# A change to a kernel

A Trainium2 kernel in raw Bass. Each change is traced through the code before it is run; then its result is given, and at the end why.

## The inputs

The reference program's inputs, by name, type and shape:

~~~text
x: float32 [16, 128, 256]
ctx_1024: float32 [16, 128, 256]
fside_BxS2_0: float32 [16, 128]
g_xattn: float32 [1]
g_ffn: float32 [1]
L0_xattn_Wq: float32 [256, 256]
L0_xattn_bq: float32 [256]
L0_xattn_Wk: float32 [256, 256]
L0_xattn_bk: float32 [256]
L0_xattn_Wv: float32 [256, 256]
L0_xattn_bv: float32 [256]
L0_xattn_Wo: float32 [256, 256]
L0_xattn_bo: float32 [256]
L0_xattn_alpha_pos: float32 [16]
L0_xattn_alpha_neg: float32 [16]
L0_xattn_gamma: float32 []
L0_xattn_delta: float32 []
L0_ffn_gate_w: float32 [256, 8]
L0_ffn_gate_b: float32 [8]
L0_ffn_w1: float32 [8, 256, 1024]
L0_ffn_b1: float32 [8, 1024]
L0_ffn_w2: float32 [8, 1024, 256]
L0_ffn_b2: float32 [8, 256]
L0_ffn_ws1: float32 [256, 1024]
L0_ffn_bs1: float32 [1024]
L0_ffn_ws2: float32 [1024, 256]
L0_ffn_bs2: float32 [256]
~~~

## The kernel

This version passes the check below. Parts that the changes do not touch are left out, as marked.

~~~python
import concourse.bass as bass
from concourse import mybir
from contextlib import ExitStack
P = 128
B, T, D = 16, 128, 256
H, HD = 16, 16
E, HID = 8, 1024
N = B * T
DC = D // P
HC = HID // P
R = 4
HR = H // R
PAIRS = B // 2
TOPK = 2
TR = 128
TH = TR // P
UPS = 2
UC = HC // UPS
TILES = N * TOPK // TR + E - 1
GROUPS = N // 512
# ... lines 21 to 23 left out
WS = 2 * 2 * DC * HID
# ... lines 25 to 27 left out
EARLY = 4
PIECES = 4 * (1 + E)
NOW = 4 * EARLY
DEEP = 3
Q4 = B // 4
# ... lines 33 to 47 stand in the diff
C_TOK = C_IOTA + E
# ... lines 49 to 53 left out
C_N = C_SECOND + 1
# ... lines 55 to 57 left out
K_GW = K_B1 + E * HC
K_N = K_GW + DC * E
V_AP, V_AN, V_GAMMA, V_DELTA, V_GX, V_GF = 0, H, 2 * H, 2 * H + 1, 2 * H + 2, 2 * H + 3
V_GB = 2 * H + 4
V_BS2 = V_GB + E
V_N = V_BS2 + D
def head(r, j):
    return 8 * (j // 2) + 2 * r + j % 2
def build(nc, x, ctxT, frac, wproj, brow, consts, cols, rows, b2, wts, xs_dram, out):
    fp32, bf16 = mybir.dt.float32, mybir.dt.bfloat16
    i32, u32 = mybir.dt.int32, mybir.dt.uint32
    ALU, ACT, AX = mybir.AluOpType, mybir.ActivationFunctionType, mybir.AxisListType
    with ExitStack() as ctx:
        def sb(name, shape, dt=fp32):
            return ctx.enter_context(nc.sbuf_tensor(name, shape, dt))
        def sem(name):
            return ctx.enter_context(nc.semaphore(name))
        W = sb("W", [P, (1 + E) * WS], bf16)
        xres = sb("xres", [P, (B - 4 + E) * D])
        xT2 = sb("xT2", [P, 2 * DC * N], bf16)
        stage = sb("stage", [P, 2 * HID])
        hbuf = sb("hbuf", [P, DEEP, 512])
        hsplit = sb("hsplit", [P, DEEP, 2, 512], bf16)
        cst = sb("cst", [P, C_N])
        col = sb("col", [P, K_N])
        row = sb("row", [P, V_N])
        upb = sb("upb", [P, P], bf16)
        oneb = sb("oneb", [P, P], bf16)
        gwhl = sb("gwhl", [P, 2, DC, E], bf16)
        ident = cst[:, C_ID:C_ID + P]
        top = [EARLY * WS]
        def under(n, dt=fp32):
            size = n * (2 if dt == fp32 else 1)
            at = top[0]
            top[0] += size
            assert top[0] <= (1 + E) * WS
            v = W[:, at:at + size]
            return v.bitcast(fp32) if dt == fp32 else v
# ... lines 96 to 106 left out
        on = under(D)
        oT = under(2 * DC * T, bf16)
# ... lines 109 to 114 stand in the diff
        pTh = [pt_all[:, 2 * i * HR * T:(2 * i + 1) * HR * T] for i in range(2)]
        pTl = [pt_all[:, (2 * i + 1) * HR * T:(2 * i + 2) * HR * T] for i in range(2)]
        late = W[:, (EARLY - 1) * WS:EARLY * WS].bitcast(fp32)
# ... lines 118 to 136 left out
        def kz_at(part, e, c):
            at = ((part * 2 + e) * DC + c) * N
# ... lines 139 to 144 stand in the diff
        xsT = [xres[:, 2 * GD + k * DC * TR:2 * GD + (k + 1) * DC * TR].bitcast(bf16) for k in range(2)]
        b2f = xres[:, 3 * GD:3 * GD + E * D]
        hs = [xT2[:, k * 2 * HC * TR:(k + 1) * 2 * HC * TR] for k in range(2)]
        st6 = sb("st6", [P, B, 6])
        mv1 = sb("mv1", [P, B, 2])
        mv2 = sb("mv2", [P, B, 2])
        rstd1 = sb("rstd1", [P, B])
        rstd2 = sb("rstd2", [P, B])
# ... lines 153 to 161 left out
        aph = sb("aph", [P, H], bf16)
# ... lines 163 to 173 stand in the diff
        ixf = sb("ixf", [P, B, TOPK])
        wt = sb("wt", [P, B, TOPK])
        wid = sb("wid", [P, B, TOPK, 2])
        ed = sb("ed", [P, B])
        meta = sb("meta", [P, TILES * TH, 2])
        posf = sb("posf", [P, TOPK, B])
        posu = sb("posu", [P, TOPK, B], u32)
# ... lines 181 to 186 stand in the diff
        idu = sb("idu", [P, 2, TH], u32)
        padt = hbuf[:].rearrange("p a n -> p (a n)")[:, 0:TH * ROW].rearrange("p (k d) -> p k d", k=TH)
        bank = [ctx.enter_context(nc.psum_tensor(f"bank{k}", [P, 512], fp32)) for k in range(8)]
        psS, psT, psO, psM = bank[0:4], bank[4:6], bank[6], bank[7]
        ld_cst, ld_row, ld_col, ld_b2 = sem("ld_cst"), sem("ld_row"), sem("ld_col"), sem("ld_b2")
# ... lines 192 to 197 left out
        pad_ready, pad_written = sem("pad_ready"), sem("pad_written")
# ... lines 199 to 212 left out
        o_ready, oT_ps, oT_hi, oT_lo, y_ps, x1_ready = (sem("o_ready"), sem("oT_ps"), sem("oT_hi"), sem("oT_lo"),
                                                        sem("y_ps"), sem("x1_ready"))
        dve_own, pool_own = sem("dve_own"), sem("pool_own")
        ln2_stat, ln2_rstd = sem("ln2_stat"), sem("ln2_rstd")
        xh2_ready, x2T_ps, x2_hi, x2_lo, gate_ps = (sem("xh2_ready"), sem("x2T_ps"), sem("x2_hi"),
                                                    sem("x2_lo"), sem("gate_ps"))
        wd_ready, we_ready, sel_ready, rank_ps, routed = (sem("wd_ready"), sem("we_ready"), sem("sel_ready"),
                                                        sem("rank_ps"), sem("routed"))
        pay_ready = sem("pay_ready")
        dispatched = [sem(f"dispatched{k}") for k in range(4)]
        su_ps, sg_ready, sd_used, acc_ready = sem("su_ps"), sem("sg_ready"), sem("sd_used"), sem("acc_ready")
        sh_ready = [sem("sh_pool"), sem("sh_dve")]
        ranks_read = sem("ranks_read")
# ... lines 226 to 232 left out
        rs_done, st_done, sh_hi, h_hi, acc_half = (sem("rs_done"), sem("st_done"),
                                                          sem("sh_hi"), sem("h_hi"), sem("acc_half"))
        passed = {}
        def wait_alone(eng, name, s, value):
            if name not in passed:
# ... lines 238 to 252 stand in the diff
            else:
                eng.wait_ge(sh_ready[1], m - POOL_SPLITS + 1)
        def piece_converted(eng, m):
            if m in VECTOR_PIECES:
                eng.wait_ge(converted_v, m - VECTOR_PIECES[0] + 1)
            else:
                eng.wait_ge(converted, m + 1 - (len(VECTOR_PIECES) if m > VECTOR_PIECES[0] else 0))
# ... lines 260 to 265 left out
        def _(sp):
# ... lines 267 to 281 left out
            def load_piece(i, k):
                m = 2 * i + k
                if m >= 2:
                    piece_converted(sp, m - 2)
                sp.dma_start(stage[:, k * HID:(k + 1) * HID], wts[m * P:(m + 1) * P, :]).then_inc(ld_st[k], 16)
            def write_pads(j, n):
                for k in range(TH):
                    sp.dma_start(xs_dram.rearrange("(j k p) d -> k p j d", k=TH, p=P)[k][:, j:j + n, :],
                                 padt[:, k:k + 1, :].to_broadcast([P, n, ROW])).then_inc(pad_written, 16)
# ... lines 291 to 313 left out
            sp.wait_ge(pad_ready, 1)
            for b in range(2, B):
                if b + 2 < B:
# ... lines 317 to 335 stand in the diff
            def load_tile(j, par):
                if not first(j, 2):
                    sp.wait_ge(xsT_ps, j - 1)
                sp.dma_start(xs[par].rearrange("p (t d) -> p t d", d=D),
                             xs_dram[bass.ds(j * TR, TR), 0:D].rearrange("(t p) d -> p t d", p=P)).then_inc(xs_in[par], 16)
# ... lines 341 to 355 stand in the diff
        @block.gpsimd
        def _(pool):
            own = [0]
            def link(ins):
                own[0] += 1
                ins.then_inc(pool_own, 1)
                pool.wait_ge(pool_own, own[0])
            def inverse_deviation(rstd, mv, lo, hi):
                link(nc.gpsimd.tensor_scalar(rstd[:, lo:hi], mv[:, lo:hi, 1], EPS, None, ALU.add))
                return nc.gpsimd.tensor_tensor(rstd[:, lo:hi], rstd[:, lo:hi], mhalf[:, lo:hi], ALU.pow)
# ... lines 366 to 370 left out
            def context_low(g):
# ... lines 372 to 374 left out
                nc.gpsimd.tensor_tensor(ctb[g % 2][:, DC * T4:2 * DC * T4], ctf[g % 2], ctb[g % 2][:, 0:DC * T4],
                                        ALU.subtract).then_inc(ct_lo, 1)
            def deviation4(g):
                pool.wait_ge(ln1_stat, 4 * (g + 1))
# ... lines 379 to 384 stand in the diff
                fq = fr[b % 4].rearrange("p (o t) -> p o t", o=1).to_broadcast([P, 4, T])
# ... lines 386 to 388 left out
                nc.gpsimd.tensor_scalar(dx, dx, cst[:, C_FLOOR:C_FLOOR + 1], cst[:, C_CEIL:C_CEIL + 1], ALU.max, ALU.min).then_inc(d_clipped, 1)
# ... lines 390 to 394 left out
            def piece_low(i, k):
                hi = W[:, bass.ds(piece_at(i, k), HID)]
                lo = W[:, bass.ds(piece_at(i, k) + DC * HID, HID)]
                pool.wait_ge(conv_hi, 2 * i + k + 1)
                nc.gpsimd.tensor_tensor(lo, stage[:, k * HID:(k + 1) * HID], hi, ALU.subtract).then_inc(converted, 1)
# ... lines 400 to 421 left out
            nc.gpsimd.tensor_scalar(bs2t, row[:, V_BS2:V_BS2 + D], tgf[:, 0:1], None, ALU.mult).then_inc(setup_pool, 1)
            for b in range(B):
                if b + 1 < B:
# ... lines 425 to 445 stand in the diff
                pool.wait_ge(pay_ready, b + 1)
                for k in range(TOPK):
# ... lines 448 to 456 stand in the diff
                wait_alone(pool, "pool", y_ready, j + 1)
                for t in range(TH):
                    if t == 0 and not first(j):
                        for k in range(TH):
                            wait_alone(pool, "pool", added[k], 16 * j)
# ... lines 462 to 470 stand in the diff
            for t in range(TH):
                pool.wait_ge(added[t], 16 * TILES)
        @block.scalar
        def _(act):
# ... lines 475 to 504 left out
            def piece_high(i, k):
                act.wait_ge(ld_st[k], 16 * i + 16)
                nc.scalar.activation(W[:, piece_at(i, k):piece_at(i, k) + HID], stage[:, k * HID:(k + 1) * HID], ACT.Copy).then_inc(conv_hi, 1)
            def exponent(n):
                act.wait_ge(sub_ps, n + 1)
                nc.scalar.activation(sc[n % R], psS[n % R][:], ACT.Exp).then_inc(probs, 1)
            def probs_high(n):
                act.wait_ge(pt_ps, n + 1)
                nc.scalar.activation(pTh[n % 2], psT[n % 2][:], ACT.Copy).then_inc(pt_hi, 1)
            def peaks_moved(u):
                act.wait_ge(mT_ps, u + 1)
                nc.scalar.activation(mts[u % 2][0:4 * HR, :], psS[2 * ((u + 1) % 2)][0:4 * HR, 0:T], ACT.Copy).then_inc(mT_ready, 1)
            def outputs_high(b):
                act.wait_ge(oT_ps, b + 1)
                if b:
                    act.wait_ge(y_ps, b)
                nc.scalar.activation(oT[:, 0:DC * T], psM[:, 0:DC * T], ACT.Copy).then_inc(oT_hi, 1)
            def norm4(g):
# ... lines 523 to 525 left out
                for s in range(4):
                    b = 4 * g + s
# ... lines 528 to 533 stand in the diff
                    act.wait_ge(d_ready, b)
                nc.scalar.activation(dtop, dx, ACT.Copy, scale=cst[:, C_LOW:C_LOW + 1]).then_inc(d_top, 1)
# ... lines 536 to 539 left out
            nc.scalar.activation(tgx[:], row[:, V_GX:V_GX + 1], ACT.Tanh).then_inc(setup_act, 1)
            nc.scalar.activation(tgf[:], row[:, V_GF:V_GF + 1], ACT.Tanh).then_inc(setup_act, 1)
# ... lines 542 to 567 left out
            for u in range(2 * B):
# ... lines 569 to 573 left out
                probs_high(2 * u)
# ... lines 575 to 620 stand in the diff
            def high_tile(j, par):
# ... lines 622 to 624 left out
                nc.scalar.activation(xsT[par][:, 0:DC * TR], bank[6 + par][:, 0:DC * TR], ACT.Copy).then_inc(xs_hi, 1)
# ... lines 626 to 635 left out
            def body(j, par, more):
# ... lines 637 to 647 stand in the diff
            own = [0]
            def link(ins):
                own[0] += 1
                ins.then_inc(dve_own, 1)
                dve.wait_ge(dve_own, own[0])
# ... lines 653 to 696 left out
            def output(b):
                dve.wait_ge(pv, R * b + R)
                if b:
                    dve.wait_ge(oT_ps, b)
                po = psO[:, 0:H * VW].rearrange("p (h d) -> p h d", d=VW)
                nc.vector.reciprocal(rs[:].rearrange("p (h o) -> p h o", o=1), po[:, :, HD:VW]).then_inc(rs_done, 1)
                dve.wait_ge(rs_done, b + 1)
                nc.vector.tensor_tensor(on.rearrange("p (h d) -> p h d", d=HD), po[:, :, 0:HD],
                                        rs[:].rearrange("p (h o) -> p h o", o=1).to_broadcast([P, H, HD]), ALU.mult).then_inc(o_ready, 1)
            def outputs_low(b):
                dve.wait_ge(oT_hi, b + 1)
                nc.vector.tensor_tensor(oT[:, DC * T:2 * DC * T], psM[:, 0:DC * T], oT[:, 0:DC * T], ALU.subtract).then_inc(oT_lo, 1)
            def residual(b):
# ... lines 710 to 721 stand in the diff
                    peaks(u + 1)
                if u % 2 == 0 and b >= 1:
                    output(b - 1)
                probs_low(2 * u)
# ... lines 726 to 735 stand in the diff
                link(nc.vector.tensor_scalar(apn[:, 1, :], row[:, V_AN:V_AN + H], cst[:, C_NEG:C_NEG + 1], row[:, V_DELTA:V_DELTA + 1],
                                             ALU.mult, ALU.mult))
# ... lines 738 to 780 left out
            dve.wait_ge(setup_act, 2)
# ... lines 782 to 867 stand in the diff
            for k in range(TOPK):
# ... lines 869 to 871 left out
            dve.wait_ge(we_ready, 1)
# ... lines 873 to 906 left out
            for c in range(HC * GROUPS - POOL_SPLITS):
                m = POOL_SPLITS + c
                dve.wait_ge(sh_hi, m + 1)
                nc.vector.tensor_tensor(hsplit[:, m % DEEP, 1, :], hbuf[:, m % DEEP, :], hsplit[:, m % DEEP, 0, :],
                                        ALU.subtract).then_inc(sh_ready[1], 1)
                if m in ROWS_AT:
                    payload(4 + ROWS_AT.index(m))
                if m in LOWS_AT:
                    q = VECTOR_PIECES[LOWS_AT.index(m)]
                    at = piece_at(q // 2, q % 2)
                    dve.wait_ge(conv_hi, q + 1)
                    nc.vector.tensor_tensor(W[:, at + DC * HID:at + (DC + 1) * HID], stage[:, q % 2 * HID:(q % 2 + 1) * HID],
# ... lines 919 to 925 stand in the diff
                if not first(j, 2):
                    dve.wait_ge(g_ready, UPS * (j - 1))
                nc.vector.tensor_copy(b1t[:, par, :], col[:, bass.ds(K_B1 + e * HC, HC)]).then_inc(b1_ready, 1)
# ... lines 929 to 934 left out
            def split_tile(j, par):
                for q in range(UPS):
# ... lines 937 to 939 left out
                    hi = hs[par][:, UC * q * TR:UC * (q + 1) * TR]
# ... lines 941 to 961 left out
            def body(j, par, more):
                if more:
                    bias_tile(j + 1, 1 - par)
                split_tile(j, par)
                if more == 2:
                    low_tile(j + 2, par)
                if not first(j):
                    weigh(j - 1, 1 - par)
# ... lines 970 to 978 left out
        def _(pe):
            def mm(o, a, b, start, stop, **kw):
                return nc.tensor.matmul(o, a, b, start=start, stop=stop, **kw)
# ... lines 982 to 1069 left out
            def weigh_values(n):
# ... lines 1071 to 1074 left out
                for j in range(HR):
                    h = head(r, j)
                    for k, (ppart, vpart) in enumerate(PARTS):
                        p = (pTl if ppart else pTh)[n % 2]
                        ins = mm(psO[:, h * VW:(h + 1) * VW], p[:, j * T:(j + 1) * T], v_at(vpart)[:, b, h, :],
                                 r == 0 and j == 0 and k == 0, k == 2, skip_group_check=True)
# ... lines 1081 to 1088 stand in the diff
            def project_o(b):
# ... lines 1090 to 1100 stand in the diff
                if g:
# ... lines 1102 to 1111 left out
            for u in range(2 * B):
# ... lines 1113 to 1117 left out
                if u % 2 == 0 and b >= 2:
# ... lines 1119 to 1124 stand in the diff
                turn_probs(2 * u + 1)
                if u + 2 < 2 * B:
                    scores(u + 2)
# ... lines 1128 to 1161 stand in the diff
                return W[:, bass.ds(base + (W2L if part else W2H) + j * D, D)]
# ... lines 1163 to 1174 left out
            def shared_up(m):
                g, j = m // HC, m % HC
                if m >= DEEP:
                    pe.wait_ge(sg_ready, m - DEEP + 1)
                n = 0
# ... lines 1180 to 1186 stand in the diff
                g, j = m // HC, m % HC
                split_ready(pe, m)
                if j == 0 and g == 1:
                    pe.wait_ge(ranks_read, 1)
# ... lines 1191 to 1200 left out
            def turn_tile(j, par):
                pe.wait_ge(xs_in[par], 16 * (j // 2) + 16 if isinstance(j, int) else 8 * (j - par) + 16)
# ... lines 1203 to 1208 left out
                ins.then_inc(xsT_ps, 1)
# ... lines 1210 to 1229 stand in the diff
            held = pe.alloc_register("held_base")
# ... lines 1231 to 1247 left out
            def down_part(j, par, base, q):
# ... lines 1249 to 1256 left out
                for c in range(UC * q, UC * (q + 1)):
                    for hpart, wpart in ((0, 0), (1, 0), (0, 1)):
                        at = (hpart * HC + c) * TR
# ... lines 1260 to 1263 left out
            def body(j, par, more):
                if not first(j):
                    down_base = pe.snap(held, min_val=2 * WS, max_val=E * 2 * WS, guaranteed_mod_val=0, out_of_modulus=2 * WS)
                up_base = base_of(j)
                pe.reg_mov(held, up_base)
                for q in range(UPS):
                    up_part(j, par, up_base, q)
                if more == 2:
                    turn_tile(j + 2, par)
# ... lines 1273 to 1283 stand in the diff
def kernel(**inputs):
# ... lines 1285 to 1332 left out
~~~

## The check

Each version is built for the chip and then run in the instruction-level simulator with its race detector on. The run must end, and the outputs must be finite and agree with the reference within bounds. A version can fail by a data race, a semaphore race, a deadlock, NaN or inf, wrong values, a read of memory that it has not written, or a refusal by the build. The simulator fills memory that was never written with NaN and refuses most reads of bytes that still belong to an earlier tile.

## Change 1, to the kernel above

~~~diff
--- before.py
+++ after.py
@@ -33,15 +33,18 @@
 T4 = 4 * T
 VW = HD + 1
 KB = 32
-PAD_TILES = (TILES - 1) // (PAIRS - 1)
-PADS = 16 * TH * (PAIRS + 1)
-POOL_PIECES_AT = (1, 3, 4, 6, 7)
-VECTOR_PIECES = range(PIECES - 12, PIECES - 4)
-HIGHS_AT = (10, 11, 13, 15, 18, 20, 22, 23)
-LOWS_AT = (11, 12, 14, 16, 19, 21, 23, 24)
-LAST_HIGHS_AT = (28, 30)
+PAD_TILES = -(-TILES // (PAIRS - 1))
+PADS = 16 * TH * PAIRS
+POOL_PIECES_AT = (4, 5, 6, 7)
+VECTOR_PIECES = range(NOW + 4, PIECES - 4)
+HIGHS_AT = (10, 11, 13, 14, 16, 17, 19, 20, 22, 24, 26, 28)
+LOWS_AT = (11, 12, 14, 15, 17, 18, 20, 21, 23, 25, 27, 29)
 ROWS_AT = (10, 11, 12, 13, 14, 15, 16, 18, 19, 20, 21, 22)
-POOL_SPLITS = HC
+POOL_SPLITS = 10
+RANKS_AT = 6
+UP_BANKS = (0, 1, 6)
+EARLY_TOKENS = B - 4
+LATE_TILES = (N * TOPK - N) // TR
 C_ID, C_UP = 0, P
 C_EVEN, C_ODD = 2 * P, 2 * P + 1
 C_IOTA = 2 * P + 2
@@ -109,6 +112,8 @@
         sc_all = under(R * HR * T)
         pt_all = under(3 * 2 * DC * D, bf16)
         wo_b = under(2 * DC * D, bf16)
+        xh2 = under(D)
+        lg = under(B * E).rearrange("p (b e) -> p b e", e=E)
         sc = [sc_all[:, r * HR * T:(r + 1) * HR * T] for r in range(R)]
         xh = sc_all[:, 0:4 * D]
         brst = sc_all[:, 4 * D:8 * D]
@@ -139,6 +144,14 @@
             return kz[:, at:at + N]
         def v_at(part):
             return v17[:, part * B * H * VW:(part + 1) * B * H * VW].rearrange("p (b h d) -> p b h d", b=B, h=H)
+        def x2_at(part, b):
+            return xT2[:, part * DC * N:(part + 1) * DC * N].rearrange("p (c n) -> p c n", c=DC)[:, :, b * T:(b + 1) * T]
+        def x2_ps(b):
+            if b < B - 3:
+                y = bank[7][:, D:2 * D]
+            else:
+                y = bank[4][:, 0:D] if b != B - 2 else bank[4][:, D:2 * D]
+            return y.rearrange("p (c t) -> p c t", c=DC)
         GD = 4 * D
         xs = [xres[:, k * TH * D:(k + 1) * TH * D] for k in range(2)]
         ysb = [[xres[:, GD + (TH * k + t) * D:GD + (TH * k + t + 1) * D] for t in range(TH)] for k in range(2)]
@@ -163,11 +176,11 @@
         idb = sb("idb", [P, P], bf16)
         bs2t = row[:, V_BS2:V_BS2 + D]
         top = [E * WS]
-        lg, mx8, ix8f, oh0, oh1, ca0, ca1, offs = (
-            under(B * E).rearrange("p (b e) -> p b e", e=E) for k in range(8))
+        mx8, ix8f, oh0, oh1, ca0, ca1, offs = (
+            under(B * E).rearrange("p (b e) -> p b e", e=E) for k in range(7))
         ix8 = ix8f.bitcast(u32)
         oh, ca = [oh0, oh1], [ca0, ca1]
-        rank = under(2 * B * E).rearrange("p (k b e) -> p k b e", k=2, e=E)
+        upto, shares = (under(E * E).rearrange("p (e f) -> p e f", f=E) for k in range(2))
         tcmp = under(TILES * E).rearrange("p (j e) -> p j e", e=E)
         selm = under(B * E, bf16).rearrange("p (b e) -> p b e", e=E)
         pay = under(4 * TOPK * ROW).rearrange("p (n k d) -> p n k d", n=4, k=TOPK)
@@ -181,6 +194,7 @@
         place = sb("place", [P, 4, TOPK], u32)
         te_i = sb("te_i", [P, E], i32)
         te = [sb(f"te{k}", [P, E]) for k in range(3)]
+        nmr2 = sb("nmr2", [P, B])
         tef = sb("tef", [P, TILES])
         tei = sb("tei", [P, TILES], i32)
         b1t = sb("b1t", [P, 2, HC])
@@ -238,15 +252,19 @@
                 passed[name] = sem(f"passed_{name}")
             eng.wait_ge(s, value)
             eng.sem_inc(passed[name], 1)
-        def tiles(eng, body):
-            body(0, 0, 2)
-            body(1, 1, 2)
-            with eng.Fori(1, TILES // 2 - 1) as i:
+        def tiles(eng, body, late=None):
+            for j in range(4):
+                body(j, j % 2, 2)
+            with eng.Fori(2, LATE_TILES // 2) as i:
+                body(2 * i, 0, 2)
+                body(2 * i + 1, 1, 2)
+            if late:
+                late()
+            with eng.Fori(LATE_TILES // 2, TILES // 2 - 1) as i:
                 body(2 * i, 0, 2)
                 body(2 * i + 1, 1, 2)
             for j in range(TILES - 3, TILES):
                 body(j, j % 2, min(2, TILES - 1 - j))
-        LN2 = ((0, B - 4), (B - 4, B))
         def split_ready(eng, m):
             if m < POOL_SPLITS:
                 eng.wait_ge(sh_ready[0], m + 1)
@@ -317,19 +335,22 @@
                     load_frac(b + 2)
                 load_piece(b // 2, b % 2)
                 if b % 2:
-                    write_pads((b // 2 - 1) * PAD_TILES, PAD_TILES)
-            write_pads((B // 2 - 1) * PAD_TILES, TILES - (B // 2 - 1) * PAD_TILES)
+                    at = (b // 2 - 1) * PAD_TILES
+                    write_pads(at, min(PAD_TILES, TILES - at))
             for k in range(TH):
                 sp.dma_start(out[N + k * P:N + (k + 1) * P, :], padt[:, 0, 0:D]).then_inc(pad_written, 16)
-            for i in range(NOW // 2, PIECES // 2 - 1):
-                load_piece(i, 0)
-                load_piece(i, 1)
             def store_group(g):
                 sp.wait_ge(acc_ready, g + 1)
                 sp.dma_start(out[g * 512:(g + 1) * 512, :].rearrange("(t p) d -> p t d", p=P),
                              xres[:, g * GD:(g + 1) * GD].rearrange("p (t d) -> p t d", d=D)).then_inc(out_written[g], 16)
+            def load_pieces(lo, hi):
+                for m in range(lo, hi):
+                    load_piece(m // 2, m % 2)
+            load_pieces(NOW, NOW + 7)
             store_group(0)
+            load_pieces(NOW + 7, NOW + 11)
             store_group(1)
+            load_pieces(NOW + 11, PIECES - 4)
             for k in range(4):
                 sp.wait_ge(dispatched[k], 16 * TOPK * B // 4)
             sp.wait_ge(out_written[0], 16)
@@ -341,15 +362,18 @@
             load_tile(0, 0)
             load_tile(1, 1)
             sp.dma_start(meta[:], xs_dram.rearrange("(j p) d -> p j d", p=P)[:, :, D:ROW]).then_inc(meta_in, 16)
-            load_piece(PIECES // 2 - 1, 0)
             store_group(2)
             load_tile(2, 0)
-            load_piece(PIECES // 2 - 1, 1)
             load_tile(3, 1)
             store_group(3)
             sp.wait_ge(out_written[3], 16)
             sp.dma_start(b2f, b2.to_broadcast([P, E * D])).then_inc(ld_b2, 16)
-            with sp.Fori(2, TILES // 2) as i:
+            load_pieces(PIECES - 4, PIECES - 2)
+            load_tile(4, 0)
+            load_piece(PIECES // 2 - 1, 0)
+            load_tile(5, 1)
+            load_piece(PIECES // 2 - 1, 1)
+            with sp.Fori(3, TILES // 2) as i:
                 load_tile(2 * i, 0)
                 load_tile(2 * i + 1, 1)
             load_tile(TILES - 1, 0)
@@ -379,6 +403,11 @@
                 link(inverse_deviation(rstd1, mv1, 4 * g, 4 * g + 4))
                 link(nc.gpsimd.tensor_tensor(nmr[:, 4 * g:4 * g + 4], mv1[:, 4 * g:4 * g + 4, 0], rstd1[:, 4 * g:4 * g + 4], ALU.mult))
                 nc.gpsimd.tensor_scalar(nmr[:, 4 * g:4 * g + 4], nmr[:, 4 * g:4 * g + 4], -1.0, None, ALU.mult).then_inc(ln1_rstd, 1)
+            def deviation2(b):
+                pool.wait_ge(ln2_stat, b + 1)
+                link(inverse_deviation(rstd2, mv2, b, b + 1))
+                link(nc.gpsimd.tensor_tensor(nmr2[:, b:b + 1], mv2[:, b:b + 1, 0], rstd2[:, b:b + 1], ALU.mult))
+                nc.gpsimd.tensor_scalar(nmr2[:, b:b + 1], nmr2[:, b:b + 1], -1.0, None, ALU.mult).then_inc(ln2_rstd, 1)
             def clip(b):
                 pool.wait_ge(ld_fr[b % 4], 16 * (b // 4 + 1))
                 fk = col[:, K_FK + 4 * b:K_FK + 4 * b + 4].rearrange("p (k o) -> p k o", o=1).to_broadcast([P, 4, T])
@@ -425,21 +454,18 @@
                     split_difference(b + 1)
                 if b + 2 < B:
                     clip(b + 2)
-                if b < B - 1:
-                    piece_low(b // 2, b % 2)
-            for lo, hi in LN2:
-                pool.wait_ge(ln2_stat, hi)
-                inverse_deviation(rstd2, mv2, lo, hi).then_inc(ln2_rstd, 1)
-                if lo == 0:
-                    piece_low(B // 2 - 1, 1)
-            for m in range(NOW, NOW + 3):
-                piece_low(m // 2, m % 2)
+                piece_low(b // 2, b % 2)
+                if b >= 2:
+                    deviation2(b - 2)
+            deviation2(B - 2)
             for m in range(POOL_SPLITS):
+                if m == 2:
+                    deviation2(B - 1)
                 pool.wait_ge(sh_hi, m + 1)
                 nc.gpsimd.tensor_tensor(hsplit[:, m % DEEP, 1, :], hbuf[:, m % DEEP, :], hsplit[:, m % DEEP, 0, :],
                                         ALU.subtract).then_inc(sh_ready[0], 1)
                 if m in POOL_PIECES_AT:
-                    q = NOW + 3 + POOL_PIECES_AT.index(m)
+                    q = NOW + POOL_PIECES_AT.index(m)
                     piece_low(q // 2, q % 2)
             pool.wait_ge(pad_written, PADS)
             for b in range(B):
@@ -448,9 +474,6 @@
                     nc.gpsimd.indirect_dma_start(
                         xs_dram, bass.IndirectOffsetOnAxis(place[:, b % 4, k:k + 1], axis=0),
                         pay[:, b % 4, k, :], None).then_inc(dispatched[b % 4], 16)
-            for i in range(PIECES // 2 - 2, PIECES // 2):
-                for k in range(2):
-                    piece_low(i, k)
             for g in range(GROUPS):
                 pool.wait_ge(out_written[g], 16)
             def add_tile(j, par):
@@ -462,9 +485,10 @@
                     nc.gpsimd.indirect_dma_start(
                         out, bass.IndirectOffsetOnAxis(idu[:, par, t:t + 1], axis=0),
                         ysb[par][t], None, compute_op=ALU.add).then_inc(added[t], 16)
-            add_tile(0, 0)
-            add_tile(1, 1)
-            with pool.Fori(1, TILES // 2) as i:
+            for j in range(4):
+                piece_low((PIECES - 4 + j) // 2, j % 2)
+                add_tile(j, j % 2)
+            with pool.Fori(2, TILES // 2) as i:
                 add_tile(2 * i, 0)
                 add_tile(2 * i + 1, 1)
             add_tile(TILES - 1, 0)
@@ -528,6 +552,15 @@
                     ins = nc.scalar.activation(xh[:, s * D:(s + 1) * D], xres[:, b * D:(b + 1) * D], ACT.Identity,
                                                scale=rstd1[:, b:b + 1], bias=nmr[:, b:b + 1])
                 ins.then_inc(xh_ready, 1)
+            def norm2(b):
+                act.wait_ge(ln2_rstd, b + 1)
+                if b:
+                    act.wait_ge(x2T_ps, b)
+                nc.scalar.activation(xh2, xres[:, b * D:(b + 1) * D], ACT.Identity,
+                                     scale=rstd2[:, b:b + 1], bias=nmr2[:, b:b + 1]).then_inc(xh2_ready, 1)
+            def inputs2_high(b):
+                act.wait_ge(x2T_ps, b + 1)
+                nc.scalar.activation(x2_at(0, b), x2_ps(b), ACT.Copy).then_inc(x2_hi, 1)
             def top_part(b):
                 act.wait_ge(d_clipped, b + 1)
                 if b:
@@ -575,46 +608,47 @@
                 probs_high(2 * u + 1)
                 if u % 2 == 0:
                     piece_high(b // 2, b % 2)
+                    if b >= 3:
+                        norm2(b - 3)
                 else:
                     if b + 2 < B:
                         top_part(b + 2)
                     if b >= 1:
                         outputs_high(b - 1)
-            def high2(i, k):
-                act.wait_ge(x2T_ps, i + 1)
-                nc.scalar.activation(xT2[:, 0:DC * N].rearrange("p (c n) -> p c n", c=DC)[:, :, bass.ds(i * 2 * T, 2 * T)],
-                                     bank[k][:].rearrange("p (c t) -> p c t", c=DC), ACT.Copy).then_inc(x2_hi, 1)
-            for i in range(PAIRS):
-                if i == 1:
+                    if b >= 3:
+                        inputs2_high(b - 3)
+            norm2(B - 3)
+            act.wait_ge(pad_written, PADS)
+            def last_tokens(m):
+                if m == 0:
                     outputs_high(B - 1)
-                high2(i, i % 3)
-                if i == 4:
-                    act.wait_ge(x1_ready, B)
-                if i in (4, 5, PAIRS - 1):
-                    m = NOW + (4, 5, PAIRS - 1).index(i)
-                    piece_high(m // 2, m % 2)
+                    inputs2_high(B - 3)
+                if m == 1:
+                    norm2(B - 2)
+                if m == 2:
+                    inputs2_high(B - 2)
+                if m == 3:
+                    norm2(B - 1)
+                if m == 4:
+                    inputs2_high(B - 1)
             for m in range(HC * GROUPS):
                 c = m % HC
                 act.wait_ge(su_ps, m + 1)
                 if m >= DEEP:
                     split_ready(act, m - DEEP)
-                nc.scalar.activation(hbuf[:, m % DEEP, :], bank[(0, 1, 7)[m % DEEP]][:], ACT.Gelu,
+                nc.scalar.activation(hbuf[:, m % DEEP, :], bank[UP_BANKS[m % DEEP]][:], ACT.Gelu,
                                      bias=col[:, K_BS1 + c:K_BS1 + c + 1]).then_inc(sg_ready, 1)
-                if m == 3:
-                    act.wait_ge(wd_ready, 1)
-                    nc.scalar.activation(ed[:], ed[:], ACT.Exp).then_inc(we_ready, 1)
                 act.wait_ge(sg_ready, m + 1)
                 if m >= DEEP:
                     act.wait_ge(sd_used, m - DEEP + 1)
                 nc.scalar.activation(hsplit[:, m % DEEP, 0, :], hbuf[:, m % DEEP, :], ACT.Copy).then_inc(sh_hi, 1)
+                last_tokens(m)
                 if m in POOL_PIECES_AT:
-                    q = NOW + 3 + POOL_PIECES_AT.index(m)
+                    q = NOW + POOL_PIECES_AT.index(m)
                     piece_high(q // 2, q % 2)
-                if m in LAST_HIGHS_AT:
-                    if m == LAST_HIGHS_AT[0]:
-                        for k in range(4):
-                            act.wait_ge(dispatched[k], 16 * TOPK * B // 4)
-                    piece_high(PIECES // 2 - 2, LAST_HIGHS_AT.index(m))
+                if m == RANKS_AT:
+                    act.wait_ge(wd_ready, 1)
+                    nc.scalar.activation(ed[:], ed[:], ACT.Exp).then_inc(we_ready, 1)
                 if m in HIGHS_AT:
                     q = VECTOR_PIECES[HIGHS_AT.index(m)]
                     piece_high(q // 2, q % 2)
@@ -637,11 +671,11 @@
                 gelu_tile(j, par)
                 if more == 2:
                     high_tile(j + 2, par)
+                if isinstance(j, int) and j < 4:
+                    piece_high((PIECES - 4 + j) // 2, j % 2)
             act.wait_ge(out_written[2], 16)
             high_tile(0, 0)
             high_tile(1, 1)
-            piece_high(PIECES // 2 - 1, 0)
-            piece_high(PIECES // 2 - 1, 1)
             tiles(act, body)
         @block.vector
         def _(dve):
@@ -710,12 +744,15 @@
                 dve.wait_ge(y_ps, b + 1)
                 xb = xres[:, b * D:(b + 1) * D]
                 nc.vector.scalar_tensor_tensor(xb, psM[:, D:2 * D], tgx[:, 0:1], xb, ALU.mult, ALU.add).then_inc(x1_ready, 1)
+            def stats2(b):
                 dve.wait_ge(x1_ready, b + 1)
-                nc.vector.bn_stats(st6[:, b, :], xb).then_inc(st_done, 1)
-            def aggregate2(lo, hi):
-                dve.wait_ge(st_done, hi)
-                for b in range(lo, hi):
-                    nc.vector.bn_aggr(mv2[:, b, :], st6[:, b, :]).then_inc(ln2_stat, 1)
+                nc.vector.bn_stats(st6[:, b, :], xres[:, b * D:(b + 1) * D]).then_inc(st_done, 1)
+            def aggregate2(b):
+                dve.wait_ge(st_done, b + 1)
+                nc.vector.bn_aggr(mv2[:, b, :], st6[:, b, :]).then_inc(ln2_stat, 1)
+            def inputs2_low(b):
+                dve.wait_ge(x2_hi, b + 1)
+                nc.vector.tensor_tensor(x2_at(1, b), x2_ps(b), x2_at(0, b), ALU.subtract).then_inc(x2_lo, 1)
             def slot(u):
                 b = u // 2
                 if u + 1 < 2 * B:
@@ -726,10 +763,23 @@
                 probs_low(2 * u + 1)
                 if u % 2 == 0 and b >= 2:
                     residual(b - 2)
-                if u % 2 == 1 and b >= 1:
-                    outputs_low(b - 1)
-                if u == 2 * B - 2:
-                    aggregate2(*LN2[0])
+                if u % 2 == 1:
+                    if b >= 2:
+                        stats2(b - 2)
+                    if b >= 1:
+                        outputs_low(b - 1)
+                    if b >= 2:
+                        aggregate2(b - 2)
+                    if b >= 3:
+                        inputs2_low(b - 3)
+                if u == 3:
+                    split_gate()
+            def split_gate():
+                dve.wait_ge(ld_col, 16)
+                gw = col[:, K_GW:K_GW + DC * E].rearrange("p (c e) -> p c e", c=DC)
+                link(nc.vector.tensor_copy(gwhl[:, 0], gw))
+                nc.vector.tensor_tensor(gwhl[:, 1], gw, gwhl[:, 0], ALU.subtract)
+                nc.vector.tensor_copy(upb[:], cst[:, C_UP:C_UP + P])
             def slopes():
                 link(nc.vector.tensor_scalar(apn[:, 0, :], row[:, V_AP:V_AP + H], cst[:, C_POS:C_POS + 1], row[:, V_DELTA:V_DELTA + 1],
                                              ALU.mult, ALU.mult))
@@ -782,86 +832,52 @@
             peaks(0)
             for u in range(2 * B):
                 slot(u)
-            dve.wait_ge(ld_col, 16)
-            gw = col[:, K_GW:K_GW + DC * E].rearrange("p (c e) -> p c e", c=DC)
-            link(nc.vector.tensor_copy(gwhl[:, 0], gw))
-            link(nc.vector.tensor_tensor(gwhl[:, 1], gw, gwhl[:, 0], ALU.subtract))
-            nc.vector.tensor_copy(upb[:], cst[:, C_UP:C_UP + P])
-            dve.wait_ge(ln2_rstd, 1)
-            dve.wait_ge(pad_written, PADS)
-            def norm2(i, k):
-                if i >= 3:
-                    dve.wait_ge(x2T_ps, i - 2)
-                if 2 * i == LN2[1][0]:
-                    dve.wait_ge(ln2_rstd, 2)
-                for s in range(2):
-                    b = 2 * i + s
-                    ins = nc.vector.tensor_scalar(hbuf[:, k, s * D:(s + 1) * D], xres[:, bass.ds(b * D, D)], mv2[:, bass.ds(b, 1), 0],
-                                                  rstd2[:, bass.ds(b, 1)], ALU.subtract, ALU.mult)
-                ins.then_inc(xh2_ready, 1)
-            def low2(i, k):
-                dve.wait_ge(x2_hi, i + 1)
-                xT = xT2[:, :].rearrange("p (k c n) -> p k c n", k=2, c=DC)
-                nc.vector.tensor_tensor(xT[:, 1, :, bass.ds(i * 2 * T, 2 * T)],
-                                        bank[k][:].rearrange("p (c t) -> p c t", c=DC),
-                                        xT[:, 0, :, bass.ds(i * 2 * T, 2 * T)], ALU.subtract).then_inc(x2_lo, 1)
-            for i in range(PAIRS):
-                norm2(i, i % 3)
-                if i == 0:
-                    output(B - 1)
-                if i == 1:
-                    residual(B - 2)
-                if i == 2:
-                    outputs_low(B - 1)
-                if i >= 2:
-                    low2(i - 2, (i - 2) % 3)
-                if i == 3:
-                    residual(B - 1)
-                    aggregate2(*LN2[1])
-            low2(PAIRS - 2, (PAIRS - 2) % 3)
-            low2(PAIRS - 1, (PAIRS - 1) % 3)
-            dve.wait_ge(gate_ps, B)
-            link(nc.vector.tensor_tensor(lg, bank[5][:, 0:B * E].rearrange("p (b e) -> p b e", e=E),
-                                         row[:, V_GB:V_GB + E].rearrange("p (o e) -> p o e", o=1).to_broadcast([P, B, E]), ALU.add))
-            for b in range(B):
-                ins = nc.vector.max(mx8[:, b, :], lg[:, b, :])
-            link(ins)
-            for b in range(B):
-                ins = nc.vector.max_index(ix8[:, b, :], mx8[:, b, :], lg[:, b, :])
-            link(ins)
+            output(B - 1)
+            residual(B - 2)
+            stats2(B - 2)
+            aggregate2(B - 2)
+            outputs_low(B - 1)
+            inputs2_low(B - 3)
+            residual(B - 1)
+            stats2(B - 1)
+            aggregate2(B - 1)
+            inputs2_low(B - 2)
+            def choose(lo, hi):
+                dve.wait_ge(gate_ps, hi)
+                link(nc.vector.tensor_tensor(lg[:, lo:hi], bank[5][:, lo * E:hi * E].rearrange("p (b e) -> p b e", e=E),
+                                             row[:, V_GB:V_GB + E].rearrange("p (o e) -> p o e", o=1).to_broadcast([P, hi - lo, E]),
+                                             ALU.add))
+                for b in range(lo, hi):
+                    ins = nc.vector.max(mx8[:, b, :], lg[:, b, :])
+                link(ins)
+                for b in range(lo, hi):
+                    ins = nc.vector.max_index(ix8[:, b, :], mx8[:, b, :], lg[:, b, :])
+                return ins
+            experts = cst[:, C_IOTA:C_IOTA + E]
+            nc.vector.tensor_tensor(upto, experts.rearrange("p (e o) -> p e o", o=1).to_broadcast([P, E, E]),
+                                    experts.rearrange("p (o f) -> p o f", o=1).to_broadcast([P, E, E]), ALU.is_ge)
+            choose(0, EARLY_TOKENS)
+            inputs2_low(B - 1)
+            link(choose(EARLY_TOKENS, B))
             nc.vector.tensor_tensor(ed[:], mx8[:, :, 1], mx8[:, :, 0], ALU.subtract).then_inc(wd_ready, 1)
             link(nc.vector.tensor_copy(ixf[:], ix8[:, :, 0:TOPK]))
-            iota = cst[:, C_IOTA:C_IOTA + E].rearrange("p (o e) -> p o e", o=1).to_broadcast([P, B, E])
+            iota = experts.rearrange("p (o e) -> p o e", o=1).to_broadcast([P, B, E])
             for k in range(TOPK):
                 ins = nc.vector.tensor_tensor(oh[k], iota, ixf[:, :, k:k + 1].to_broadcast([P, B, E]), ALU.is_equal)
             link(ins)
             nc.vector.tensor_tensor(selm, oh[0], oh[1], ALU.add).then_inc(sel_ready, 1)
+            counted, base, ends = te
             dve.wait_ge(rank_ps, 1)
-            nc.vector.tensor_copy(rank.rearrange("p k b e -> p (k b e)"), bank[4][:, 0:2 * B * E]).then_inc(ranks_read, 1)
+            link(nc.vector.tensor_scalar(te_i[:], bank[4][:, B * E:(B + 1) * E], float(TR - 1), None, ALU.add))
+            link(nc.vector.tensor_single_scalar(te_i[:], te_i[:], TR.bit_length() - 1, op=ALU.arith_shift_right))
+            link(nc.vector.tensor_copy(counted[:], te_i[:]))
+            link(nc.vector.tensor_tensor(shares, upto, counted[:].rearrange("p (o f) -> p o f", o=1).to_broadcast([P, E, E]), ALU.mult))
+            link(nc.vector.tensor_reduce(ends[:], shares, AX.X, ALU.add))
+            link(nc.vector.tensor_tensor(base[:], ends[:], counted[:], ALU.subtract))
+            nc.vector.scalar_tensor_tensor(offs, base[:].rearrange("p (o e) -> p o e", o=1).to_broadcast([P, B, E]), float(TR),
+                                           bank[4][:, 0:B * E].rearrange("p (b e) -> p b e", e=E),
+                                           ALU.mult, ALU.add).then_inc(ranks_read, 1)
             dve.wait_ge(ranks_read, 1)
-            rows_before, cnt = rank[:, 0], rank[:, 1]
-            link(nc.vector.tensor_copy(ca[0], cnt))
-            a = 0
-            step = 1
-            while step < B:
-                nc.vector.tensor_copy(ca[1 - a][:, 0:step, :], ca[a][:, 0:step, :])
-                link(nc.vector.tensor_tensor(ca[1 - a][:, step:B, :], ca[a][:, step:B, :], ca[a][:, 0:B - step, :], ALU.add))
-                a, step = 1 - a, 2 * step
-            nc.vector.tensor_tensor(offs, ca[a], cnt, ALU.subtract)
-            link(nc.vector.tensor_scalar(te_i[:], ca[a][:, B - 1, :], float(TR - 1), None, ALU.add))
-            link(nc.vector.tensor_single_scalar(te_i[:], te_i[:], TR.bit_length() - 1, op=ALU.arith_shift_right))
-            nc.vector.tensor_copy(te[0][:], te_i[:])
-            link(nc.vector.tensor_copy(te[1][:], te_i[:]))
-            k, step = 1, 1
-            while step < E:
-                nc.vector.tensor_copy(te[3 - k][:, 0:step], te[k][:, 0:step])
-                link(nc.vector.tensor_tensor(te[3 - k][:, step:E], te[k][:, step:E], te[k][:, 0:E - step], ALU.add))
-                k, step = 3 - k, 2 * step
-            ends, base = te[k], te[3 - k]
-            link(nc.vector.tensor_tensor(base[:], ends[:], te[0][:], ALU.subtract))
-            link(nc.vector.tensor_scalar(base[:], base[:], float(TR), None, ALU.mult))
-            link(nc.vector.tensor_tensor(offs, offs, rows_before, ALU.add))
-            link(nc.vector.tensor_tensor(offs, offs, base[:].rearrange("p (o e) -> p o e", o=1).to_broadcast([P, B, E]), ALU.add))
             for k in range(TOPK):
                 ins = nc.vector.tensor_tensor(ca[k], offs, oh[k], ALU.mult)
             link(ins)
@@ -919,7 +935,7 @@
                                             W[:, at:at + HID], ALU.subtract).then_inc(converted_v, 1)
                 if c == 0:
                     tile_table()
-                if m % HC == 1:
+                if c == 0 or m > HC + 1 and m % HC == 1:
                     accumulate(m // HC - 1)
             def bias_tile(j, par):
                 e = dve.value_load(tei[0:1, bass.ds(j, 1)], min_val=0, max_val=E - 1)
@@ -1081,8 +1097,6 @@
                 ins.then_inc(pv, 1)
             def turn_o(b):
                 pe.wait_ge(o_ready, b + 1)
-                if b:
-                    pe.wait_ge(x1_ready, b)
                 for c in range(DC):
                     ins = nc.tensor.transpose(psM[:, c * T:(c + 1) * T], on[:, c * P:(c + 1) * P], ident)
                 ins.then_inc(oT_ps, 1)
@@ -1090,11 +1104,23 @@
                 pe.wait_ge(oT_lo, b + 1)
                 if b == 0:
                     pe.wait_ge(w_lo, 4)
+                if b >= 2:
+                    pe.wait_ge(x2_lo, b - 1)
                 for n, (opart, wpart) in enumerate(PARTS):
                     for c in range(DC):
                         at = (opart * DC + c) * T
                         mm(psM[:, D:2 * D], oT[:, at:at + T], wp_c(3, wpart, c), n + c == 0, False)
                 mm(psM[:, D:2 * D], oneb[:], brows[:, 3 * D:4 * D], False, True).then_inc(y_ps, 1)
+            def turn2(b):
+                pe.wait_ge(xh2_ready, b + 1)
+                if b < B - 3:
+                    pe.wait_ge(x1_ready, b + 2)
+                elif b == B - 1:
+                    pe.wait_ge(x2_lo, b - 1)
+                y = x2_ps(b)
+                for c in range(DC):
+                    ins = nc.tensor.transpose(y[:, c, :], xh2[:, c * P:(c + 1) * P], ident)
+                ins.then_inc(x2T_ps, 1)
             pe.wait_ge(ld_cst, 16)
             for g in range(Q4):
                 project_keys(g)
@@ -1119,6 +1145,8 @@
                     project_o(b - 2)
                 if u % 2 == 1 and b >= 1:
                     turn_o(b - 1)
+                    if b >= 3:
+                        turn2(b - 3)
                 turn_probs(2 * u)
                 if u + 1 < 2 * B:
                     turn_peaks(u + 1)
@@ -1128,34 +1156,36 @@
             weigh_values(4 * B - 2)
             weigh_values(4 * B - 1)
             project_o(B - 2)
-            def turn2(i, k):
-                pe.wait_ge(xh2_ready, i + 1)
-                if i >= 3:
-                    pe.wait_ge(x2_lo, i - 2)
-                for c in range(DC):
-                    for s in range(2):
-                        ins = nc.tensor.transpose(bank[k][:, (c * 2 + s) * T:(c * 2 + s + 1) * T],
-                                                  hbuf[:, k, s * D + c * P:s * D + (c + 1) * P], ident)
-                ins.then_inc(x2T_ps, 1)
-            def gate(i):
-                pe.wait_ge(x2_lo, i + 1)
-                for s in range(2):
-                    b = 2 * i + s
+            def gate(lo, hi):
+                pe.wait_ge(x2_lo, hi)
+                for b in range(lo, hi):
                     for c in range(DC):
                         for p in range(4):
-                            ins = mm(bank[5][:, bass.ds(b * E, E)], xT2[:, bass.ds((p % 2) * DC * N + c * N + b * T, T)],
+                            ins = mm(bank[5][:, b * E:(b + 1) * E], xT2[:, (p % 2) * DC * N + c * N + b * T:(p % 2) * DC * N + c * N + (b + 1) * T],
                                      gwhl[:, p // 2, c, :], c == 0 and p == 0, c == DC - 1 and p == 3)
                     ins.then_inc(gate_ps, 1)
-            for i in range(PAIRS):
-                if i == 1:
-                    turn_o(B - 1)
-                turn2(i, i % 3)
-                if i == 2:
+            def ranks():
+                pe.wait_ge(sel_ready, 1)
+                sel = selm.rearrange("p b e -> p (b e)")
+                for b in range(B):
+                    mm(bank[4][:, B * E:(B + 1) * E], oneb[:], sel[:, b * E:(b + 1) * E], b == 0, b == B - 1)
+                mm(bank[4][:, 0:B * E], upb[:], sel, True, False, skip_group_check=True)
+                for b in range(1, B):
+                    ins = mm(bank[4][:, b * E:B * E], oneb[:], sel[:, 0:(B - b) * E], False, b == B - 1, skip_group_check=True)
+                ins.then_inc(rank_ps, 1)
+            def last_tokens(m):
+                if m == 0:
                     project_o(B - 1)
-                if i >= 3:
-                    gate(i - 3)
-            for i in range(PAIRS - 3, PAIRS):
-                gate(i)
+                    turn2(B - 2)
+                if m == 1:
+                    gate(EARLY_TOKENS, B - 2)
+                if m == 2:
+                    turn2(B - 1)
+                    gate(B - 2, B - 1)
+                if m == 3:
+                    gate(B - 1, B)
+                if m == RANKS_AT:
+                    ranks()
             def w_up(base, part, c, j):
                 return W[:, bass.ds(base + (W1L if part else W1H) + c * HID + j * P, P)]
             def w_down(base, part, j):
@@ -1180,7 +1210,7 @@
                 for wpart, xpart in ((0, 0), (1, 0), (0, 1)):
                     for c in range(DC):
                         at = xpart * DC * N + c * N + g * 512
-                        ins = mm(bank[(0, 1, 7)[m % DEEP]][:], w_up(0, wpart, c, j), xT2[:, at:at + 512], n == 0, n == 5)
+                        ins = mm(bank[UP_BANKS[m % DEEP]][:], w_up(0, wpart, c, j), xT2[:, at:at + 512], n == 0, n == 5)
                         n += 1
                 ins.then_inc(su_ps, 1)
             def shared_down(m):
@@ -1210,20 +1240,19 @@
             piece_converted(pe, 3)
             shared_up(0)
             shared_up(1)
+            turn_o(B - 1)
+            turn2(B - 3)
+            gate(0, EARLY_TOKENS)
             for m in range(HC * GROUPS):
                 if m + 2 < HC * GROUPS:
                     shared_up(m + 2)
-                if m == 1:
-                    pe.wait_ge(sel_ready, 1)
-                    sel = selm.rearrange("p b e -> p (b e)")
-                    mm(bank[4][:, 0:B * E], upb[:], sel, True, True)
-                    mm(bank[4][:, B * E:2 * B * E], oneb[:], sel, True, True).then_inc(rank_ps, 1)
                 if m == HC * GROUPS - 2:
+                    pe.wait_ge(sg_ready, m)
                     turn_tile(0, 0)
                 if m == HC * GROUPS - 1:
-                    pe.wait_ge(sg_ready, HC * GROUPS)
                     turn_tile(1, 1)
                 shared_down(m)
+                last_tokens(m)
             def base_of(j):
                 e = pe.value_load(tei[0:1, bass.ds(j, 1)], min_val=0, max_val=E - 1)
                 return (e + 1) * (2 * WS)
@@ -1273,11 +1302,9 @@
                 if not first(j):
                     for q in range(UPS):
                         down_part(j - 1, 1 - par, down_base, q)
-                if isinstance(j, int) and j == 1:
-                    piece_converted(pe, PIECES - 1)
             piece_converted(pe, VECTOR_PIECES[0] - 1)
             piece_converted(pe, VECTOR_PIECES[-1])
-            tiles(pe, body)
+            tiles(pe, body, lambda: piece_converted(pe, PIECES - 1))
             last_base = pe.snap(held, min_val=2 * WS, max_val=E * 2 * WS, guaranteed_mod_val=0, out_of_modulus=2 * WS)
             for q in range(UPS):
                 down_part(TILES - 1, (TILES - 1) % 2, last_base, q)
~~~

### Trace

1. The diff in order.
- Constants: PAD_TILES, PADS, the piece schedules, POOL_SPLITS=10, RANKS_AT=6, UP_BANKS=(0,1,6), EARLY_TOKENS=12, LATE_TILES=16.
- `xh2`, `lg` join the first `under` region; `x2_at` names xT2; `x2_ps` names bank 7 columns D:2D or bank 4 halves.
- Slot 8 temporaries: `rank` goes, `upto` and `shares` come; `nmr2` is new.
- `tiles` unrolls four bodies and takes `late`.
- SP: pads, piece loads, group stores and tile loads are reordered.
- Pool: `deviation2` per token tile, ten splits, pieces 32 to 35 inside the first four adds.
- ACT: `norm2`, `inputs2_high`, `last_tokens`.
- DVE: `stats2`, `aggregate2`, `inputs2_low`, `split_gate`, `choose`, a shorter rank chain.
- PE: `turn_o` loses a wait; `turn2`, `gate`, `ranks` and `last_tokens` are rebuilt.

2. Counts. TILES = 4096/128+7 = 39, TH = 1, PAD_TILES = ceil(39/7) = 6. The odd b from 3 to 15 give seven calls at 0, 6, ..., 36, the last of 3 tiles. With the one `out` pad that is eight DMAs, and PADS = 16·8. PIECES = 36, NOW = 16, VECTOR_PIECES = 20 to 31, and both schedules hold twelve entries. `piece_converted` of 32 asks for 33−12 = 21: the pool has converted 0 to 19, then 32. The counts close.

3. Does SP deadlock with the stores? Load 22 needs piece 20 low, at DVE m=11. `store_group(0)` needs `accumulate(0)`, which `c == 0` calls at m=10. Load 26 needs piece 24 low at m=17, where `accumulate(1)` follows. Load 27 needs 25 low at m=18, and its high is at ACT m=20. The tail runs forward too: load 34 needs piece 32, converted before `add_tile(0)`; load 35 needs 33, after `add_tile(0)`. Tile 6 follows load 35 and is needed only in body 4. No cycle.

4. Do the last tokens deadlock? PE m=0 runs `project_o(15)`, needing oT_lo 16, hence ACT m=0 `outputs_high(15)`, hence `turn_o(15)` before the loop. `turn2(14)` needs ACT m=1 `norm2(14)`, whose su_ps 2 is already issued. PE m=2 `turn2(15)` needs ACT m=3, which needs su_ps 4 (issued at PE m=1), sd_used 1 and pool `deviation2(15)` at m=2. `gate(15)` at m=3 needs ACT m=4, with su_ps 5 issued at PE m=2. `ranks` at m=6 precedes the wait `ranks_read` at m=8. All waits point backward.

5. Is xT2 complete when `shared_up(0)` reads it before any gate? `project_o(14)` passed `pe.wait_ge(x2_lo, b - 1)` with 13, and group 0 needs only tiles 0 to 3. Later groups follow the gates. Whether a left-out view aliases xT2 during attention is not printed.

6. Ranks. The counts group at columns 128:136 opens and closes first. Then `mm(bank[4][:, 0:B * E], ..., True, False...)` clears the bits and sets them on 0:128, and each later matmul adds sel shifted by b tiles. That is the exclusive prefix over tiles, as the Trainium skill's PSUM page describes accumulation. `upto` is 1 where e ≥ f, so `ends` is an inclusive sum and `base` the exclusive one. Values close.

7. Late expert. Seven experts hold at most 2048 pairs each; expert 7 begins only after at least 4096−2048 pairs of the first seven, that is tile 16. `late()` stands before Fori 8, whose first body is tile 16. It closes.

8. Bank 7, the removed wait. Was `pe.wait_ge(x1_ready, b)` in `turn_o` covered otherwise? For the bytes of psM[:, 0:D], yes: `project_o(b-1)` waited oT_lo b. For the bank: DVE slot u=2(b+1) runs `output(b)` and afterwards `residual(b-1)`, which reads psM[:, D:2D]. `turn_o(b)` now waits only o_ready b+1, which fires before that residual. The printed waits leave PE writing columns 0:D while DVE may read D:2D of the same bank; intervening PE waits are partly left out, so this instance alone is only possible.

9. Bank 7, the new transpose. At odd u with b=5: `turn_o(4)` increments oT_ps to 5, then `turn2(2)` waits xh2_ready 3 and x1_ready 4 and writes bank[7][:, D:2D]. ACT `outputs_high(4)` waits oT_ps 5 and y_ps 4, then reads psM[:, 0:D]; DVE `outputs_low(4)` reads it next. Does any wait order `turn2(2)` against those reads? x1_ready 4 is `residual(3)`, one slot earlier, and xh2_ready 3 is ACT `norm2(2)` in the previous slot. Neither is after `outputs_high(4)`. So PE's write and ACT's read of bank 7, same partitions, start from the same event and are unordered. The next `turn2` wait on columns D:2D only protects other bytes.

10. Then ACT `inputs2_high(2)` reads bank 7 D:2D after x2T_ps 3, while DVE `outputs_low(4)` reads 0:D after oT_hi 5. Nothing orders these two either: `outputs_low` waits only oT_hi, and `inputs2_high` follows on ACT immediately. The PSUM page of the Trainium skill counts reads against reads on one bank and quadrant as a collision, at disjoint columns too.

11. Bank 5. `choose(0, 12)` waits gate_ps 12 and reads columns 0:96 directly after `inputs2_low(14)`. That same x2_lo 15 releases PE `gate(14, 15)`, writing columns 112:120 (after `turn2(15)`, which needs xh2_ready 16). DVE has nothing holding it until PE is done. The previous version waited gate_ps B before any read. Unordered again.

12. Bank 4. `turn2(14)` writes D:2D after xh2_ready 15; DVE `inputs2_low(13)` may still read 0:D, being released by x2_hi 14 only. The byte reuse by `turn2(15)` is guarded by x2_lo 14; the bank is not.

13. Weighing. Byte order, counts, tile bounds and waits close wherever printed. What remains is bank exclusion: the former waits kept each bank to one engine in the traced places, and the new ones separate columns only. The firmest case is step 9, met from b=3 onward on every token tile; steps 10 to 12 repeat it. Whether the detector judges by bank or only by bytes decides the outcome, so the doubt is large. The forecast is a data race of the bank-conflict kind, first in bank 7 between `turn2` and `outputs_high`.

Verdict before the run: it fails with a data race (chance of passing: 45 in 100).

### Result

The version failed with a data race.

~~~text
PsumBankConflict: PSUM bank conflict (core 0): PE WRITE(bank7) and the earlier DVE READ(bank7) both use PSUM bank 7, partitions 0-31, and nothing orders them: the earlier instruction is DVE instruction #147 and engine PE is only synchronized with DVE instructions through #146.
Prior Instruction I-2190 : DVE TensorScalarPtr wait:S[y_ps]>=1 out=[dt.float32@xres_set:[[5120, 128], [1, 256]]] in=[dt.float32@bank7_set+256:[[512, 128], [1, 256]], dt.float32@tgx_set:[[1, 128], [1, 1]], dt.float32@xres_set:[[5120, 128], [1, 256]]] op0=AluOpType.mult reverse0=False op1=AluOpType.add reverse1=False apply_transpose=False is_tensor_scalar_addr=False is_scalar_tensor_tensor=True is_tensor_tensor_scan=False negate_second_output=False  update:S[x1_ready]++1
Current Instruction I-4578 :  PE Matmult wait:S[o_ready]>=2 out=[dt.float32@bank7_set:[[512, 128], [1, 128]]] in=[dt.float32@cst_set:[[369, 128], [1, 128]], dt.float32@W_set+31872:[[36864, 128], [1, 128]]] start_tensor_calc=True stop_tensor_calc=True is_transpose=True tile_size=(128, 128) tile_position=(0, 0) 
~~~

## Trying a fix

Step 8 found it: DVE #147 is `residual(0)`, y_ps>=1; PE's I-4578 is `turn_o(1)`, o_ready>=2. Restore the x1_ready wait. Steps 9 to 11 need mending too. Step 12's place is guarded by `project_o(15)`; `turn2(15)` against `inputs2_low(14)` is not.

~~~diff
--- before.py
+++ after.py
@@ -614,8 +614,8 @@
                     if b + 2 < B:
                         top_part(b + 2)
+                    if b >= 3:
+                        inputs2_high(b - 3)
                     if b >= 1:
                         outputs_high(b - 1)
-                    if b >= 3:
-                        inputs2_high(b - 3)
             norm2(B - 3)
             act.wait_ge(pad_written, PADS)
@@ -844,5 +844,5 @@
             inputs2_low(B - 2)
             def choose(lo, hi):
-                dve.wait_ge(gate_ps, hi)
+                dve.wait_ge(gate_ps, max(hi, B - 1))
                 link(nc.vector.tensor_tensor(lg[:, lo:hi], bank[5][:, lo * E:hi * E].rearrange("p (b e) -> p b e", e=E),
                                              row[:, V_GB:V_GB + E].rearrange("p (o e) -> p o e", o=1).to_broadcast([P, hi - lo, E]),
@@ -1098,4 +1098,6 @@
             def turn_o(b):
                 pe.wait_ge(o_ready, b + 1)
+                if b:
+                    pe.wait_ge(x1_ready, b)
                 for c in range(DC):
                     ins = nc.tensor.transpose(psM[:, c * T:(c + 1) * T], on[:, c * P:(c + 1) * P], ident)
@@ -1117,5 +1119,5 @@
                     pe.wait_ge(x1_ready, b + 2)
                 elif b == B - 1:
-                    pe.wait_ge(x2_lo, b - 1)
+                    pe.wait_ge(x2_lo, b)
                 y = x2_ps(b)
                 for c in range(DC):
~~~

`turn_o` follows the residual again. With `inputs2_high` first, ACT enters bank 7 after both transposes, and oT_hi releases DVE after both ACT reads. `turn2(15)` waits for x2_lo 15; `choose(0, 12)` waits for gate_ps 15, while `gate(15, 16)` still needs the later x2_lo 16. Every new wait looks back to work already reachable, so a deadlock is unlikely. Left-out aliases and the rebuilt piece schedule could still hide a second fault. Chance of passing: 66 in 100.

The patched version passed the check.

The run confirms the patch as a whole, in the simulator and not on a chip; no run tested any hunk alone. The restored wait cures the reported fault. "Steps 9 to 11 need mending too" is wrong for step 9, whose pair is likely already ordered through the left-out `turn_probs`; the reorder serves step 10. Given up: `choose(0, 12)` may no longer read before gates 12 to 14 finish.

## Why change 1 failed

The rule comes from the message: two engines using one PSUM bank and the same partitions must be ordered, even at disjoint columns. The deleted `if b:` / `pe.wait_ge(x1_ready, b)` in `turn_o` was the protection in the earlier passing kernel.

A chip could be harmed too (not run). The Trainium skill's PSUM page says a TensorE write and a VectorE access to one bank and quadrant at once raise `PSUM_COLLISION`, with colliding reads mostly wrong, disjoint columns included. Whether the two overlap depends on timing.

The trace in hindsight. Step 8 found the removed wait and the exact pair, and that decides the case.

Step 13 is false: "first in bank 7 between `turn2` and `outputs_high`". The first report comes before any `turn2` is issued, since that needs b=3. Its ranking of step 9 as "firmest" therefore misplaced the cause.

The result settles the doubt in step 13 whether the detector judges by bank: it does. Step 8 left its instance "only possible" because some PE waits are left out; the message shows none of them covers it.

Steps 9 to 12 were not reported. Step 9 is likely false where it says nothing orders `turn2(2)` against `outputs_high(4)`. ACT runs `probs_high(2 * u + 1)` first, which at u=11 waits `pt_ps` 24. PE issues `turn_probs(23)`, whose left-out body likely raises it, after `turn2(2)`. The first sentence of step 12 is false because `project_o(15)`, just before `turn2(14)`, waits `x2_lo` 14, which is `inputs2_low(13)`.

Steps 10 and 11 stand on the printed code. The patched version orders what they left open: ACT runs `inputs2_high` before `outputs_high`, so `oT_hi` covers both reads, and `choose(0, 12)` waits `gate_ps` 15. It also closes the pair in bank 4 that the end of step 12 rightly left open, `turn2(15)` against `inputs2_low(14)`, by the wait for `x2_lo` 15.

To carry over. When a change removes a wait whose bytes are still protected, or puts a new tenant in other columns of a PSUM bank, check that every pair of engines using that bank in the same 32-partition quadrant is still ordered, reads included.
